# A change to a kernel

A Trainium2 kernel in raw Bass. Each change is traced through the code before it is run; then its result is given, and at the end why.

## The inputs

From the reference program:

~~~python
kernel_name = 'mk_prb_d1_jaxref_r8_56cd9b'
~~~

The reference program's inputs, by name, type and shape:

~~~text
L0_attn_query: float32 [16, 512, 128]
L0_attn_W_qkv: float32 [384, 128]
L0_attn_b_qkv: float32 [384]
L0_attn_W_out: float32 [128, 128]
L0_attn_b_out: float32 [128]
L0_attn_quantum_weights: float32 [4, 8, 8]
L0_attn_photonic_phases: float32 [16, 128]
L0_attn_entanglement_gates: float32 [3, 8, 4]
L0_attn_superposition_logits: float32 [4]
L0_ffn_Wg: float32 [128, 8]
L0_ffn_W1: float32 [8, 128, 512]
L0_ffn_b1: float32 [8, 512]
L0_ffn_W2: float32 [8, 512, 128]
L0_ffn_b2: float32 [8, 128]
~~~

## The kernel

This version passes the check below. Parts that the changes do not touch are left out, as marked.

~~~python
import math
from contextlib import ExitStack
import concourse.bass as bass
from concourse import mybir
ALU = mybir.AluOpType
ACT = mybir.ActivationFunctionType
F32 = mybir.dt.float32
BF16 = mybir.dt.bfloat16
I32 = mybir.dt.int32
U32 = mybir.dt.uint32
AX_X = mybir.AxisListType.X
P = 128
T = 4
BT = P * T
C = 128
NH = 8
HD = C // NH
# ... lines 18 to 20 left out
E = 8
HID = 512
HC = HID // P
QKV = 3 * C
# ... lines 25 to 34 left out
GROUP = 4
GT = GROUP * T
TILES = 2 * GROUP * BT // P + E - 1
# ... lines 38 to 46 left out
ABS_PARTS = [part for t in range(T)
# ... lines 48 to 50 left out
XS = 2
XN = 6
YS = 6
WS = 3
XT = 5
# ... lines 56 to 61 stand in the diff
    def value(self, k, n=None):
        return k * self.per + (self.per if n is None else n)
class Landing:
    def __init__(self, sems, dmas=1):
        self.sems, self.dmas = sems, dmas
    def of(self, k):
        return self.sems[k % len(self.sems)]
    def value(self, k):
        return (k // len(self.sems) + 1) * 16 * self.dmas
def bc_mid(ap, n):
    return ap.unsqueeze(1).to_broadcast([ap.shape[0], n, ap.shape[1]])
def bc_last(ap, n):
    return ap.unsqueeze(2).to_broadcast([ap.shape[0], ap.shape[1], n])
def build(nc, query, W_qkv, b_qkv, W_out, b_out, quantum_weights, photonic_phases, entanglement_gates,
          superposition_logits, Wg, W1, b1, W2, b2, out):
    B, S, _ = query.shape
    NB = B * S // BT
    NG = NB // GROUP
    x_dram = query.rearrange("b s c -> (b s) c")
    out_dram = out.rearrange("b s c -> (b s) c")
    w_cat = nc.dram_tensor("w_cat", [E, P, WCOLS], F32, kind="Internal").ap()
# ... lines 83 to 89 left out
    for b in range(NB):
        g, r = b // GROUP, b % GROUP
# ... lines 92 to 97 left out
    with ExitStack() as ctx:
        def sb(name, shape, dtype=F32):
            return ctx.enter_context(nc.sbuf_tensor(name, shape, dtype))
        def psum(name, shape):
            return ctx.enter_context(nc.psum_tensor(name, shape, F32))
        def sem(name):
            return ctx.enter_context(nc.semaphore(name))
        def signal(name, per=1):
            return Signal(sem(name), per)
        def landing(name, n, dmas=1):
            return Landing([sem(f"{name}_{i}") for i in range(n)], dmas)
# ... lines 109 to 111 left out
        same_expert = sb("same_expert", [P, E])
        earlier_tile = sb("earlier_tile", [P, P])
        grid = sb("grid", [1, TILES])
        w_proj = sb("w_proj", [P, QKV])
        w_gate = sb("w_gate", [P, E])
        b_parts = sb("b_parts", [96, QKV], BF16)
        pick = sb("pick", [96, P], BF16)
        w_outT = sb("w_outT", [P, C])
        b1_cols = sb("b1_cols", [P, E * HC])
# ... lines 121 to 137 left out
        eps_ln = sb("eps_ln", [P, 1])
        eps_amp = sb("eps_amp", [P, 1])
        tiny = sb("tiny", [P, 1])
        rank = sb("rank", [P, E])
        x_sb = sb("x_sb", [P, XS, T, C])
# ... lines 143 to 148 stand in the diff
        qkv = sb("qkv", [P, T, QKV])
        ss = sb("ss", [P, 2, T * 3 * NH])
        norm = sb("norm", [P, T * 3 * NH])
        rnorm = sb("rnorm", [P, T * 3 * NH])
# ... lines 153 to 157 left out
        sqx = sb("sqx", [P, 2, BT])
        sqy = sb("sqy", [P, 2, BT])
        xy1 = sb("xy1", [P, 2, 2, BT])
        x1, y1 = xy1[:, 0], xy1[:, 1]
        xy2 = sb("xy2", [P, 2, 2, BT])
        x2, y2 = xy2[:, 0], xy2[:, 1]
        z0p, z0m = xy2[:, 0], xy2[:, 1]
        sq = xy2.rearrange("p a g c -> p (a g c)")[:, 0:T * QKV].rearrange("p (t c) -> p t c", t=T)
        fxyT = sb("fxyT", [P, 2, 2, BT])
# ... lines 167 to 212 left out
        wqkv_rows = hid.rearrange("p a c n -> p (a c n)")[:, 0:QKV].rearrange("p (r c) -> p r c", r=3)
        wout_rows = hid.rearrange("p a c n -> p (a c n)")[:, QKV:QKV + C]
        b1_rows = turned[0:E * HC, 0, 0, :]
        b_in = got[0:96, 0].rearrange("p k t c -> p (k t c)")[:, 0:QKV]
        b_rest = got[0:96, 0].rearrange("p k t c -> p (k t c)")[:, 512:512 + QKV]
# ... lines 218 to 220 left out
        ps_q = psum("ps_q", [P, 4 * C])
        ps_t = psum("ps_t", [P, 512])
        ps_f = psum("ps_f", [P, 4, P])
        p_cols = ps_k[:, 0:QKV]
        ps_u = ps_t.rearrange("p (m c) -> p m c", m=2)
        weights_in = sem("weights_in")
        params_in = sem("params_in")
        bias_in = sem("bias_in")
# ... lines 229 to 236 left out
        setup_copied = sem("setup_copied")
# ... lines 238 to 240 left out
        logits_shifted = sem("logits_shifted")
        const_act = sem("const_act")
        entangle_consts = sem("entangle_consts")
# ... lines 244 to 249 stand in the diff
        rows_landed = landing("rows_landed", XT)
        y_stored = landing("y_stored", FS)
        got_landed = landing("got_landed", 2, 2 * T)
        scattered = [sem(f"scattered_{g}") for g in range(NG)]
        ln_step = signal("ln_step", T + 8)
        sd_ready = signal("sd_ready")
        xn_ready = signal("xn_ready", T)
        xT_psum = signal("xT_psum")
        xnT_ready = signal("xnT_ready")
        scores_psum = signal("scores_psum")
        scores_ready = signal("scores_ready")
# ... lines 261 to 353 left out
        def pattern_operands(k, m):
            for n, (t, kind) in enumerate(PATTERN_SETS[m]):
                q = kq[:, t, 3, :] if kind == 2 else ps_q[:, kind * C:(kind + 1) * C]
                yield (n, q.rearrange("p (i d) -> p i d", d=HD).unsqueeze(2).to_broadcast([P, NH, NH, HD]),
                       kq[:, t, kind, :].rearrange("p (j d) -> p j d", d=HD).unsqueeze(1).to_broadcast([P, NH, NH, HD]))
        def weighted_operands(k, m):
            t, c = m // 2, 2 * (m % 2)
            w = expo[:, t, c:c + 2, :].rearrange("p c (i j) -> p (c i) j", j=NH)
            w = w.unsqueeze(2).to_broadcast([P, 2 * NH, HD, NH])
            v = vT[:, k % 2, t].unsqueeze(1).to_broadcast([P, 2 * NH, HD, NH])
# ... lines 364 to 368 left out
        def weighted_slot(slot, m):
            if ("weighted", m) in PE_UNITS:
                return prod[:, slot, :].rearrange("p (j g d) -> p j g d", d=HD, j=NH)
# ... lines 372 to 377 stand in the diff
            return x_turn(n) + 2
        def rows_at(tile):
            return slice(tile % TILES * P, tile % TILES * P + P)
# ... lines 381 to 390 stand in the diff
                src = x_dram[k * BT:(k + 1) * BT, :].rearrange("(t p) c -> p t c", p=P)
                sp.dma_start(yacc[:, k % YS], src).then_inc(base_loaded.of(k), 16)
            def store(k):
                sp.wait_ge(added_step.sem, added_step.value(combine_order.index(k)))
                dst = out_dram[k * BT:(k + 1) * BT, :].rearrange("(t p) c -> p t c", p=P)
                sp.dma_start(dst, yacc[:, k % YS]).then_inc(stored.of(k), 16)
            def load_weights(n):
                g, s = n // TILES, n % TILES
                if s == 0:
                    sp.wait_ge(rows_ready.sem, rows_ready.value(g))
                    if g == 0:
                        sp.wait_ge(cat_made, 16 * (HC + 2))
                e = sp.value_load(tile_expert[0:1, g % GS, s:s + 1], min_val=0, max_val=E - 1)
                if n >= WS:
                    sp.wait_ge(turn_psum.sem, turn_psum.value(y_turn(n - WS)))
                sp.dma_start(w_tile[:, n % WS, :], w_cat[bass.ds(e, 1), :, :].rearrange("e p c -> p (e c)")
                             ).then_inc(w_landed.of(n), 16)
                sp.dma_start(b2_tile[:, n % WS, :], b2[bass.ds(e, 1), :]).then_inc(w_landed.of(n), 16)
            def load_rows(n):
                if n % TILES == 0:
                    sp.wait_ge(scattered[n // TILES], 16 * 2 * GT)
                if n >= XT:
                    sp.wait_ge(turn_copied.sem, turn_copied.value(x_turn(n - XT)))
                sp.dma_start(x_tile[:, n % XT, :], rows_in[n // TILES % GS][rows_at(n), :]).then_inc(rows_landed.of(n), 16)
# ... lines 415 to 426 stand in the diff
            sp.dma_start(wout_rows[:, 0:2 * HD], W_out[:, (NH - 2) * HD:C]).then_inc(weights_in, 16)
            sp.dma_start(wout_rows[:, 2 * HD:C], W_out[:, 0:(NH - 2) * HD]).then_inc(weights_in, 16)
            sp.dma_start(w_gate[:], Wg).then_inc(weights_in, 16)
            flat = photonic_phases.rearrange("a b -> (a b)")
            diag = flat[0:(HD - 1) * (C + 1) + 1:C + 1]
            sp.dma_start(prow[:, 0:16], diag.unsqueeze(0), allow_slow_non_contiguous=True).then_inc(params_in, 16)
# ... lines 433 to 441 stand in the diff
                sp.dma_start(dst, zeros.unsqueeze(1).to_broadcast([P, 3, ROWS // 3])).then_inc(rows_cleared, 16)
            sp.dma_start(w_cat[:, :, 0:HID], W1).then_inc(cat_made, 16)
            for c in range(HC):
                sp.dma_start(w_cat[:, :, HID + c * C:HID + (c + 1) * C],
                             W2[:, c * P:(c + 1) * P, :]).then_inc(cat_made, 16)
# ... lines 447 to 454 stand in the diff
                if exists(ln_block(k + 1)):
                    load_x(ln_block(k + 1))
                if exists(k):
# ... lines 458 to 473 left out
            for b in range(NB - YS, NB):
                sp.wait_ge(stored.of(b), stored.value(b))
        @block.tensor
        def _(pe):
            pe.wait_ge(ident_made, 2)
            pe.wait_ge(weights_in, 96)
            for r in range(3):
                last = nc.tensor.transpose(ps_t[:, r * P:(r + 1) * P], wqkv_rows[:, r, :], ident[:])
            last = nc.tensor.transpose(ps_t[:, 3 * P:4 * P], wout_rows, ident[:])
            last.then_inc(setup_psum, 1)
# ... lines 484 to 487 left out
            nc.tensor.transpose(ps_q[:, 0:E * HC], b1_rows, ident[0:E * HC, 0:E * HC]).then_inc(setup_psum, 1)
            pe.wait_ge(ones_made, 2)
            nc.tensor.matmul(ps_f[:, 0, :], ones[:], below_diag[:], start=True, stop=True).then_inc(setup_psum, 1)
            def tile_turn(n, sig):
                pe.wait_ge(rows_landed.of(n), rows_landed.value(n))
# ... lines 493 to 497 left out
            def tile_up(n):
                pe.wait_ge(turn_copied.sem, turn_copied.value(x_turn(n)))
                pe.wait_ge(w_landed.of(n), w_landed.value(n))
                if n >= 2:
                    pe.wait_ge(hidden_ready.sem, hidden_ready.value(n - 2))
                for c in range(HC):
                    last = nc.tensor.matmul(ps_h[:, n % 2, c, :], w_tile[:, n % WS, c * P:(c + 1) * P],
                                            turned[:, x_turn(n) % FS, 0, :], start=True, stop=True)
                last.then_inc(hidden_psum.sem, 1)
# ... lines 507 to 513 left out
            def tiles(k, first, last):
                for n in step_tiles.get(k, [])[first:last]:
# ... lines 516 to 525 left out
            def turn_x(k):
                pe.wait_ge(xn_ready.sem, xn_ready.value(k))
                for t in range(T):
                    last = nc.tensor.transpose(ps_t[:, t * P:(t + 1) * P], xn[:, k % XN, t, :], ident[:])
                last.then_inc(xT_psum.sem, 1)
# ... lines 531 to 537 stand in the diff
                pe.wait_ge(picked_ready.sem, picked_ready.value(g))
                if g == 0:
                    pe.wait_ge(route_consts, 2)
                m = picked.rearrange("p t e -> p (t e)")
                nc.tensor.matmul(ps_t[:, 0:P], m, ones[:], start=True, stop=True).then_inc(sums_psum.sem, 1)
            def rank_rows(g):
                m = picked.rearrange("p t e -> p (t e)")
                pe.wait_ge(sums_copied.sem, sums_copied.value(g))
                nc.tensor.matmul(ps_t[:, P:2 * P], below_diag[:], m, start=True, stop=False)
                nc.tensor.matmul(ps_t[:, P:2 * P], tile_sums[:], earlier_tile[:], start=False, stop=True)
                nc.tensor.matmul(ps_t[:, 2 * P:2 * P + E], tile_sums[:], same_expert[:],
                                 start=True, stop=True).then_inc(rank_psum.sem, 1)
            def project(k, at):
                pe.wait_ge(xnT_ready.sem, xnT_ready.value(k))
                if k == 0:
                    pe.wait_ge(setup_copied, 4)
                    pe.wait_ge(bias_split, 10)
                for t in at:
# ... lines 556 to 559 left out
                    nc.tensor.matmul(p_cols, xnT[:, k % XN, t * P:(t + 1) * P], w_proj[:], start=True, stop=False)
                    nc.tensor.matmul(p_cols, pick[:], b_parts[:], start=False, stop=True).then_inc(proj_psum.sem, 1)
            def sums(k, unit):
# ... lines 563 to 569 left out
                for j in range(NH):
                    last = nc.tensor.matmul(ps_u[:, ABS_PARTS[part].index(unit[1]), :], ident[:], prod[:, slot, j * 256:(j + 1) * 256],
                                            start=(j == 0), stop=(j == NH - 1))
                last.then_inc(pe_sum.sem, 1)
            def turn_m(k):
                pe.wait_ge(meas_ready.sem, meas_ready.value(k))
                pe.wait_ge(abs_ready.sem, abs_ready.value(k, PE_PARTS[-1] + 1))
                for t in range(T):
                    last = nc.tensor.transpose(ps_t[:, t * P:(t + 1) * P], meas[:, t, :], ident[:])
                last.then_inc(mT_psum.sem, 1)
            def project_out(k):
                pe.wait_ge(mT_ready.sem, mT_ready.value(k))
                for t in range(T):
                    at = slice(t * P, (t + 1) * P)
                    nc.tensor.matmul(ps_t[:, at], measT[:, at], w_outT[:], start=True, stop=False)
                    last = nc.tensor.matmul(ps_t[:, at], ones[0:1, :], b_out_row[:], start=False, stop=True)
                last.then_inc(o_psum.sem, 1)
            def control_tiles(k):
# ... lines 588 to 590 left out
                for g in range(2):
                    for t in range(T):
                        last = nc.tensor.transpose(ps_r[:, g, t * P:(t + 1) * P], a0[:, t, g, 0:C], ident[:])
                    last.then_inc(ct_psum.sem, 1)
            def target_tiles(k):
                for g in range(2):
                    pe.wait_ge(sq0_ready.sem, sq0_ready.value(k, g + 1))
                    for t in range(T):
                        last = nc.tensor.transpose(ps_r[:, g, t * P:(t + 1) * P], a0[:, t, g, HD:HC1], ident[:])
                    last.then_inc(ct_psum.sem, 1)
# ... lines 601 to 619 left out
            def k_operands(k, t):
# ... lines 621 to 629 left out
                at = slice(t * P, (t + 1) * P)
# ... lines 631 to 637 left out
            def q_operands(k, t):
                if t >= 1:
                    pe.wait_ge(own_prod.sem, own_prod.value(k, t))
                elif k >= 1:
                    pe.wait_ge(own_prod.sem, own_prod.value(k - 1, T))
# ... lines 643 to 656 stand in the diff
                    k_operands(k, 1)
                tiles(k, 0, 1)
                if exists(k):
                    q_operands(k, 1)
                if routed is not None:
                    if exists(o):
                        pe.wait_ge(abs_ready.sem, abs_ready.value(o, PE_PARTS[-1] + 1))
                    else:
                        pe.wait_ge(scores_ready.sem, scores_ready.value(GROUP))
# ... lines 666 to 708 left out
                if exists(j):
# ... lines 710 to 713 left out
                    turn_x(j)
                    score(j)
# ... lines 716 to 720 left out
                if exists(k):
                    if exists(j):
                        pe.wait_ge(scores_ready.sem, scores_ready.value(j))
# ... lines 724 to 732 left out
        def _(act):
            act.wait_ge(setup_psum, 1)
            act.activation(w_proj[:], ps_t[:, 0:QKV], ACT.Copy).then_inc(setup_copied, 1)
            act.activation(w_outT[:], ps_t[:, QKV:QKV + C], ACT.Copy).then_inc(setup_copied, 1)
            act.wait_ge(setup_psum, 2)
            act.activation(par[:], ps_k[:, 0:120], ACT.Copy).then_inc(setup_copied, 1)
            act.wait_ge(setup_psum, 3)
            act.activation(b1_cols[:], ps_q[:, 0:E * HC], ACT.Copy).then_inc(setup_copied, 1)
            def angle_tables():
                act.wait_ge(angles_reduced, 1)
                act.activation(sin_t, rem, ACT.Sin).then_inc(const_act, 1)
                act.activation(kk, rem, ACT.Abs).then_inc(const_act, 1)
                act.wait_ge(angles_folded, 1)
# ... lines 746 to 761 stand in the diff
                for t in range(T):
                    act.activation(xn[:, k % XN, t, :], x_sb[:, k % XS, t, :], ACT.Identity,
                                   bias=moments[:, 3, t:t + 1], scale=rstd[:, t:t + 1]).then_inc(xn_ready.sem, 1)
            def copy_xT(k):
                act.wait_ge(xT_psum.sem, xT_psum.value(k))
                if k >= XN:
                    act.wait_ge(proj_psum.sem, proj_psum.value(k - XN))
                act.activation(xnT[:, k % XN, :], ps_t[:], ACT.Copy).then_inc(xnT_ready.sem, 1)
            def copy_proj(k, at):
                if k >= 1:
                    o = k - 1
                    act.wait_ge(v_ready.sem, v_ready.value(o))
                    act.wait_ge(a0_ready.sem, a0_ready.value(o))
                    act.wait_ge(xy_turned.sem, xy_turned.value(o))
                    act.wait_ge(sq2_ready.sem, sq2_ready.value(o))
                for t in at:
                    act.wait_ge(proj_psum.sem, proj_psum.value(k, t + 1))
                    act.activation(qkv[:, t, :], p_cols, ACT.Copy).then_inc(qkv_ready.sem, 1)
                    act.activation(sq[:, t, :], p_cols, ACT.Square).then_inc(sq_ready.sem, 1)
            def norm_sqrt(k):
# ... lines 782 to 784 left out
                act.activation(norm[:], ss[:, 1, :], ACT.Sqrt).then_inc(norm_ready.sem, 1)
            def control0(k):
# ... lines 787 to 792 left out
                for z, at in ((z0p, 0), (z0m, 2)):
                    act.activation(z, sqx[:], ACT.Identity, bias=cols[:, at + 1:at + 2],
                                   scale=cols[:, at:at + 1]).then_inc(z0_ready.sem, 1)
# ... lines 796 to 806 left out
            def turn(k):
                act.wait_ge(d1_ready.sem, d1_ready.value(k))
                act.activation(x1, y2, ACT.Copy, scale=cols[:, 5:6]).then_inc(turn_made.sem, 1)
                act.activation(y1, x2, ACT.Copy, scale=cols[:, 6:7]).then_inc(turn_made.sem, 1)
# ... lines 811 to 822 left out
            def copy_sums(g):
                act.wait_ge(sums_psum.sem, sums_psum.value(g))
                act.activation(tile_sums[:], ps_t[:, 0:P], ACT.Copy).then_inc(sums_copied.sem, 1)
            def score_exp(k):
# ... lines 827 to 830 left out
                for c in range(NC):
                    act.activation(expo[:, :, c, :], below[:], ACT.Exp,
                                   scale=gain[:, c:c + 1]).then_inc(exp_ready.sem, 1)
            def amplitude(k):
                act.wait_ge(probs_step.sem, probs_step.value(k))
                act.activation(expo[:], expo[:], ACT.Sqrt, bias=eps_amp[:, 0:1]).then_inc(amp_ready.sem, 1)
            def abs_sign(k, n):
# ... lines 838 to 845 left out
                circuits = slice(c, c + 2 * len(units))
                dst = u[:, t, circuits, :]
                src = dst
                if ("weighted", units[0]) in PE_UNITS:
                    src = ps_u[:, 0:len(units), :].rearrange("p m (c e) -> p (m c) e", c=2)
                act.activation(u_sgn[:, t, circuits, :], src, ACT.Sign, bias=tiny[:, 0:1]).then_inc(sgn_ready.sem, 1)
                act.wait_ge(sgn_ready.sem, sgn_ready.value(k, n + 1))
                act.activation(dst, src, ACT.Abs).then_inc(abs_ready.sem, 1)
            def copy_turn(e, parts):
                act.wait_ge(turn_psum.sem, turn_psum.value(e))
                if e >= FS:
# ... lines 857 to 859 left out
                    if s >= 2:
                        act.wait_ge(y_stored.of(g * TILES + s - 2), y_stored.value(g * TILES + s - 2))
                act.activation(turned[:, e % FS, parts, :], ps_f[:, parts, :], ACT.Copy).then_inc(turn_copied.sem, 1)
            def gelu(n):
# ... lines 864 to 866 left out
                for c in range(HC):
                    act.activation(hid[:, n % 2, c, :], ps_h[:, n % 2, c, :], ACT.Gelu,
                                   bias=w_tile[:, n % WS, HID + HC * C + c:HID + HC * C + c + 1]).then_inc(hidden_ready.sem, 1)
            def tiles(k, first, last):
                for n in step_tiles.get(k, [])[first:last]:
                    s = n % TILES
                    if s == 0:
                        copy_turn(x_turn(n), slice(0, 1))
                        copy_turn(x_turn(n + 1), slice(0, 1))
# ... lines 876 to 878 left out
                    copy_turn(y_turn(n), slice(0 if s + 2 < TILES else 1, 2))
            def copy_mT(k):
                act.wait_ge(mT_psum.sem, mT_psum.value(k))
# ... lines 882 to 893 stand in the diff
                    copy_tile(k, 1)
                tiles(k, 0, 1)
                if routed is not None:
# ... lines 897 to 925 left out
                if exists(j):
                    ln_sd(j)
# ... lines 928 to 954 left out
        def _(pool):
# ... lines 956 to 972 left out
            pool.wait_ge(bias_in, 48)
# ... lines 974 to 981 left out
            def products(k, unit):
                n = POOL_UNITS.index(unit)
                slot_summed(pool, k, POOL_UNITS, 1, n)
                if unit[0] == "pattern":
                    pool.wait_ge(kq_copied.sem, kq_copied.value(k, PATTERN_SETS[unit[1]][-1][0] + 1))
                    for part, q, other in pattern_operands(k, unit[1]):
                        last = pool.tensor_tensor(set_of(2, part), q, other, ALU.mult)
                else:
                    pool.wait_ge(amp_ready.sem, amp_ready.value(k))
                    w, v = weighted_operands(k, unit[1])
                    dst = weighted_slot(2, unit[1])
                    n = w.shape[1] // 4
                    for part in range(4):
                        at = slice(part * n, (part + 1) * n)
                        last = pool.tensor_tensor(dst[:, at], w[:, at], v[:, at], ALU.mult)
                last.then_inc(pool_prod.sem, 1)
# ... lines 998 to 1005 left out
            def scatter(g, at):
# ... lines 1007 to 1011 left out
                for t in at:
                    j = g * GROUP + t // T
                    pool.wait_ge(xn_ready.sem, xn_ready.value(j))
                    for choice in range(2):
                        pool.indirect_dma_start(
                            out=rows_in[g % GS], out_offset=bass.IndirectOffsetOnAxis(ap=row_of[:, g % GS, choice, t:t + 1], axis=0),
                            in_=xn[:, j % XN, t % T, :], in_offset=None).then_inc(scattered[g], 16)
            def gather(k):
                g, at = k // GROUP, combine_order.index(k)
                last = (g + 1) * TILES - 1
                for n in range(last - FS + 1, last + 1):
                    pool.wait_ge(y_stored.of(n), y_stored.value(n))
                if at >= 2:
                    pool.wait_ge(added_step.sem, added_step.value(at - 2))
                for t in range(T):
                    for choice in range(2):
                        pool.indirect_dma_start(
                            out=got[:, at % 2, choice, t, :], out_offset=None, in_=rows_out[g % GS],
                            in_offset=bass.IndirectOffsetOnAxis(ap=row_of[:, g % GS, choice, k % GROUP * T + t:k % GROUP * T + t + 1],
                                                                axis=0)).then_inc(got_landed.of(at), 16)
# ... lines 1032 to 1053 left out
        def _(dve):
            steps = [0]
            def const(ins, named=None):
                if named is None:
                    steps[0] += 1
                    ins.then_inc(const_step, 1)
                    dve.wait_ge(const_step, steps[0])
                else:
                    ins.then_inc(named, 1)
                    dve.wait_ge(named, 1)
# ... lines 1064 to 1069 left out
            def angle_constants():
                dve.wait_ge(setup_copied, 3)
# ... lines 1072 to 1127 left out
                for n, turned_by in ((0, ct), (1, st)):
                    const(dve.tensor_copy(turn_row[:, n, HD:C].rearrange("p (h d) -> p h d", d=HD), bc_last(turned_by[:, 0:NT], HD)))
                    const(dve.tensor_copy(turn_row[:, n, 0:HD], turned_by[:, NT:NH].to_broadcast([P, HD])))
# ... lines 1131 to 1137 left out
                def place(name, at, of, row):
                    n = row.shape[1]
                    const(dve.tensor_tensor(mat(name)[:, at * HD:(at + n) * HD].rearrange("p (h d) -> p h d", d=HD),
                                            ident[:, of * HD:(of + n) * HD].rearrange("p (h d) -> p h d", d=HD),
                                            bc_last(row, HD), ALU.mult))
                for depth in (1, 2):
                    rows = slice(depth * NT, (depth + 1) * NT)
# ... lines 1145 to 1151 left out
            def route_constants():
                dve.wait_ge(ident_made, 2)
                dve.wait_ge(ones_made, 2)
                const(dve.tensor_reduce(same_expert[:], ident[:].rearrange("p (t e) -> p e t", e=E), AX_X, ALU.add))
                dve.tensor_tensor(earlier_tile[:].rearrange("p (t e) -> p t e", e=E),
                                  below_diag[:].rearrange("p (t e) -> p t e", e=E), bc_mid(same_expert[:], GT),
                                  ALU.mult).then_inc(route_consts, 1)
                dve.wait_ge(setup_psum, 4)
                dve.tensor_scalar(grid[:], ps_f[0:1, 0, 0:TILES], float(P), None, ALU.mult).then_inc(route_consts, 1)
# ... lines 1161 to 1192 stand in the diff
                                  ALU.add).then_inc(ss_step.sem, 1)
                dve.wait_ge(ss_step.sem, ss_step.value(k, 1))
                dve.tensor_scalar(ss[:, 1, :], ss[:, 0, :], 1e-24, None, ALU.max).then_inc(ss_step.sem, 1)
            def normalise(k):
# ... lines 1197 to 1199 left out
                dve.reciprocal(rnorm[:], rnorm[:]).then_inc(rnorm_step.sem, 1)
# ... lines 1201 to 1206 left out
                dve.tensor_tensor(a0[:, :, :, 0:C].rearrange("p t q (h d) -> p (t q) h d", d=HD),
                                  qkv[:, :, 0:2 * C].rearrange("p t (g d) -> p t g d", d=HD),
                                  rn[:, :, 0:2 * NH].unsqueeze(3).to_broadcast([P, T, 2 * NH, HD]), ALU.mult)
                last_heads = qkv[:, :, 0:2 * C].rearrange("p t (q c) -> p t q c", q=2)[:, :, :, NT * HD:C]
                last_norms = rn[:, :, 0:2 * NH].rearrange("p t (q h) -> p t q h", q=2)[:, :, :, NT]
                tt(a0[:, :, :, C:HC1], last_heads, last_norms.unsqueeze(3).to_broadcast([P, T, 2, HD]), ALU.mult, a0_ready)
                tt(vT[:, k % 2].rearrange("p t d j -> p t j d"),
                   qkv[:, :, 2 * C:QKV].rearrange("p t (g d) -> p t g d", d=HD),
                   rn[:, :, 2 * NH:3 * NH].unsqueeze(3).to_broadcast([P, T, NH, HD]), ALU.mult, v_ready)
            def value_phase(k):
# ... lines 1217 to 1223 left out
                dve.scalar_tensor_tensor(f_tmp[:, 1], vsum[:], 0.0, f_tmp[:, 0],
                                         ALU.is_lt, ALU.subtract).then_inc(phase_step.sem, 1)
# ... lines 1226 to 1229 left out
            def route(g):
# ... lines 1231 to 1237 left out
                dve.wait_ge(scores_ready.sem, scores_ready.value(GROUP * g + GROUP - 1))
# ... lines 1239 to 1249 left out
                dve.tensor_tensor(r_one[:, 2, :], second, best, ALU.subtract).then_inc(router_diff.sem, 1)
# ... lines 1251 to 1255 left out
            def route_gates(g):
                dve.wait_ge(router_exp.sem, router_exp.value(g))
                if g >= GS:
                    dve.wait_ge(added_step.sem, added_step.value((g - GS + 1) * GROUP - 1))
# ... lines 1260 to 1262 left out
                dve.reciprocal(w_one, w_two).then_inc(gates_step.sem, 1)
                dve.wait_ge(gates_step.sem, gates_step.value(g, 2))
                tt(w_two, r_one[:, 3, :], w_one, ALU.mult, gates_step)
            def row_numbers(g):
# ... lines 1267 to 1290 left out
                if g >= GS:
                    dve.wait_ge(added_step.sem, added_step.value((g - GS + 1) * GROUP - 1))
                    dve.wait_ge(w_landed.of((g - GS + 1) * TILES - 1), w_landed.value((g - GS + 1) * TILES - 1))
                dve.tensor_copy(row_of[:, g % GS, 0, :], r_one[:, 0, :]).then_inc(rows_ready.sem, 1)
                dve.tensor_copy(row_of[:, g % GS, 1, :], r_one[:, 1, :]).then_inc(rows_ready.sem, 1)
                dve.tensor_scalar(tile_expert[:, g % GS, :], r_tmp.rearrange("p a t e -> p (a t e)")[0:1, 0:TILES], 1.0, None,
                                  ALU.subtract).then_inc(rows_ready.sem, 1)
            def products(k, unit):
# ... lines 1299 to 1301 left out
                if unit[0] == "pattern":
                    dve.wait_ge(q_psum.sem, q_psum.value(k, TILE_UNITS[unit[1]] + 1))
                    dve.wait_ge(kq_copied.sem, kq_copied.value(k, TILE_UNITS[unit[1]] + 1))
                    for part, q, other in pattern_operands(k, unit[1]):
                        last = dve.tensor_tensor(set_of(slot, part), q, other, ALU.mult)
                else:
                    dve.wait_ge(amp_ready.sem, amp_ready.value(k))
                    w, v = weighted_operands(k, unit[1])
                    last = dve.tensor_tensor(weighted_slot(slot, unit[1]), w, v, ALU.mult)
                last.then_inc(own_prod.sem, 1)
            def sums(k, unit):
# ... lines 1313 to 1319 left out
                if kind == "pattern":
                    (t, _), (t2, _) = PATTERN_SETS[m]
                    dst = pat[:, t, 0:2, :] if t == t2 else pat[:, t:t2 + 1, 2, :]
                    src = prod[:, slot, :].rearrange("p (n g d) -> p n g d", n=2, d=HD)
                else:
# ... lines 1325 to 1329 left out
                    dst = u[:, t, c:c + 2, :].rearrange("p c e -> p (c e)")
                    src = prod[:, slot, :].rearrange("p (g j) -> p g j", j=NH)
                dve.tensor_reduce(dst, src, AX_X, ALU.add).then_inc(summed.sem, 1)
# ... lines 1333 to 1349 left out
            def turned_states(k):
# ... lines 1351 to 1353 left out
                for n, (dst, src, add) in enumerate(((fxT, x2, x1), (fyT, y2, y1))):
                    dve.wait_ge(turn_made.sem, turn_made.value(k, n + 1))
                    dve.scalar_tensor_tensor(dst, src, cols[:, 4:5], add, ALU.mult, ALU.add).then_inc(xy_turned.sem, 1)
# ... lines 1357 to 1378 left out
            def probabilities(k):
# ... lines 1380 to 1383 left out
                dve.reciprocal(rz[:], zsum[:]).then_inc(probs_step.sem, 1)
# ... lines 1385 to 1394 left out
            def measure(k):
# ... lines 1396 to 1399 left out
                tt(meas[:].rearrange("p t (i d) -> p t i d", d=HD), msum[:].rearrange("p t (i d) -> p t i d", d=HD),
                   phase[:, k % 2].unsqueeze(2).to_broadcast([P, T, NH, HD]), ALU.mult, meas_ready)
            def add_out(k):
                dve.wait_ge(o_psum.sem, o_psum.value(k))
                dve.wait_ge(base_loaded.of(k), base_loaded.value(k))
                tt(yacc[:, k % YS], ps_t[:].rearrange("p (t c) -> p t c", t=T), yacc[:, k % YS], ALU.add, attn_added)
            def combine(k):
                g, at = k // GROUP, combine_order.index(k)
                dve.wait_ge(got_landed.of(at), got_landed.value(at))
                dve.wait_ge(gates_step.sem, gates_step.value(g))
                dve.wait_ge(attn_added.sem, attn_added.value(k))
                for choice in range(2):
                    for t in range(T):
                        if choice == 1:
                            dve.wait_ge(added_step.sem, added_step.value(at, t + 1))
                        tile = k % GROUP * T + t
# ... lines 1416 to 1426 stand in the diff
                if exists(k):
                    products(k, ("pattern", 0))
                    sums(k, ("pattern", 0))
# ... lines 1430 to 1520 left out
~~~

## The check

Each version is built for the chip and then run in the instruction-level simulator with its race detector on. The run must end, and the outputs must be finite and agree with the reference within bounds. A version can fail by a data race, a semaphore race, a deadlock, NaN or inf, wrong values, a read of memory that it has not written, or a refusal by the build. The simulator fills memory that was never written with NaN and refuses most reads of bytes that still belong to an earlier tile.

## Change 1, to the kernel above

~~~diff
--- before.py
+++ after.py
@@ -56,6 +56,7 @@
 FS = 4
 GS = 3
 FIRST_ROWS = 10
+FIRST = GROUP + 1
 class Signal:
     def __init__(self, sem, per):
         self.sem, self.per = sem, per
@@ -143,6 +144,10 @@
         stats = sb("stats", [P, T, 6])
         moments = sb("moments", [P, 4, T])
         sd = sb("sd", [P, T])
+        stats0 = sb("stats0", [P, FIRST * T, 6])
+        moments0 = sb("moments0", [P, 4, FIRST * T])
+        sd0 = sb("sd0", [P, FIRST * T])
+        rstd0 = sb("rstd0", [P, FIRST * T])
         rstd = sb("rstd", [P, T])
         xn = sb("xn", [P, XN, T, C])
         xnT = sb("xnT", [P, XN, BT])
@@ -244,6 +249,11 @@
         consts_ready = sem("consts_ready")
         route_consts = sem("route_consts")
         x_loaded = landing("x_loaded", XS)
+        first_loaded = landing("first_loaded", FIRST)
+        first_stats = sem("first_stats")
+        first_var = sem("first_var")
+        first_sd = sem("first_sd")
+        first_moments = sem("first_moments")
         base_loaded = landing("base_loaded", YS)
         stored = landing("stored", YS)
         w_landed = landing("w_landed", WS, 2)
@@ -372,6 +382,8 @@
             return prod[:, slot, :].rearrange("p (g d j) -> p g d j", d=HD, j=NH)
         def mat(name):
             return mats[:, MATS.index(name), :]
+        def scores_at(k):
+            return ps_q[:, k * T * E:(k + 1) * T * E] if k < FIRST else ps_t[:, 0:T * E]
         def x_turn(n):
             return n // TILES * (TILES + 2) + n % TILES
         def y_turn(n):
@@ -381,10 +393,13 @@
         @block.sync
         def _(sp):
             def load_x(k):
-                if k >= XS:
+                if k >= FIRST + XS:
                     sp.wait_ge(xn_ready.sem, xn_ready.value(k - XS))
                 src = x_dram[k * BT:(k + 1) * BT, :].rearrange("(t p) c -> p t c", p=P)
-                sp.dma_start(x_sb[:, k % XS], src).then_inc(x_loaded.of(k), 16)
+                sp.dma_start(x_sb[:, k % XS], src).then_inc(x_loaded.of(k - FIRST), 16)
+            def load_first(k):
+                src = x_dram[k * BT:(k + 1) * BT, :].rearrange("(t p) c -> p t c", p=P)
+                sp.dma_start(xn[:, k], src).then_inc(first_loaded.of(k), 16)
             def load_base(k):
                 if k >= YS:
                     sp.wait_ge(stored.of(k), stored.value(k - YS))
@@ -415,12 +430,8 @@
             def store_tile(n):
                 sp.wait_ge(turn_copied.sem, turn_copied.value(y_turn(n)))
                 sp.dma_start(rows_out[n // TILES % GS][rows_at(n), :], turned[:, y_turn(n) % FS, 1, :]).then_inc(y_stored.of(n), 16)
-            for k in range(XS):
-                load_x(k)
+            load_first(0)
             qk, v_at = 2 * C, 2 * C + (NH - 2) * HD
-            for dst, src in ((slice(0, qk), slice(0, qk)), (slice(qk, qk + 2 * HD), slice(v_at, QKV)),
-                             (slice(qk + 2 * HD, QKV), slice(qk, v_at))):
-                sp.dma_start(b_in[:, dst], b_qkv[src].unsqueeze(0).to_broadcast([96, dst.stop - dst.start])).then_inc(bias_in, 16)
             sp.dma_start(wqkv_rows[:, 0:2, :], W_qkv[0:qk, :].rearrange("(r p) c -> p r c", p=P)).then_inc(weights_in, 16)
             sp.dma_start(wqkv_rows[0:2 * HD, 2, :], W_qkv[v_at:QKV, :]).then_inc(weights_in, 16)
             sp.dma_start(wqkv_rows[2 * HD:P, 2, :], W_qkv[qk:v_at, :]).then_inc(weights_in, 16)
@@ -433,9 +444,13 @@
             sp.dma_start(prow[:, 16:112], entanglement_gates.rearrange("a b c -> (a b c)").unsqueeze(0)).then_inc(params_in, 16)
             sp.dma_start(prow[:, 112:116], quantum_weights[:, 0, 0].unsqueeze(0), allow_slow_non_contiguous=True).then_inc(params_in, 16)
             sp.dma_start(prow[:, 116:120], superposition_logits.unsqueeze(0)).then_inc(params_in, 16)
+            for k in range(1, FIRST):
+                load_first(k)
+            for dst, src in ((slice(0, qk), slice(0, qk)), (slice(qk, qk + 2 * HD), slice(v_at, QKV)),
+                             (slice(qk + 2 * HD, QKV), slice(qk, v_at))):
+                sp.dma_start(b_in[:, dst], b_qkv[src].unsqueeze(0).to_broadcast([96, dst.stop - dst.start])).then_inc(bias_in, 16)
             sp.dma_start(b1_rows, b1.rearrange("e (c p) -> (e c) p", p=P)).then_inc(small_in, 16)
             sp.dma_start(b_out_row[:], b_out.unsqueeze(0)).then_inc(small_in, 16)
-            load_x(XS)
             sp.wait_ge(zeroed, 1)
             for rows in rows_in:
                 dst = rows.rearrange("(p a n) c -> p a (n c)", p=P, a=3)
@@ -447,8 +462,7 @@
             sp.wait_ge(setup_copied, 4)
             sp.dma_start(w_cat[:, :, HID + HC * C:WCOLS].rearrange("e p c -> p e c"),
                          b1_cols.rearrange("p (e c) -> p e c", e=E)).then_inc(cat_made, 16)
-            for k in range(XS + 1, GROUP + 2):
-                load_x(k)
+            load_x(FIRST)
             for k in STEPS:
                 for b in combined_at.get(k - 1, []):
                     store(b)
@@ -531,7 +545,8 @@
             def score(k):
                 pe.wait_ge(xnT_ready.sem, xnT_ready.value(k))
                 for t in range(T):
-                    last = nc.tensor.matmul(ps_t[:, t * E:(t + 1) * E], xnT[:, k % XN, t * P:(t + 1) * P], w_gate[:],
+                    at = scores_at(k)
+                    last = nc.tensor.matmul(at[:, t * E:(t + 1) * E], xnT[:, k % XN, t * P:(t + 1) * P], w_gate[:],
                                             start=True, stop=True)
                 last.then_inc(scores_psum.sem, 1)
             def sum_rows(g):
@@ -643,14 +658,14 @@
                 at = slice(t * P, (t + 1) * P)
                 nc.tensor.transpose(ps_q[:, 0:C], fxT[:, 0, at], ident[:])
                 nc.tensor.transpose(ps_q[:, C:2 * C], fyT[:, 0, at], ident[:]).then_inc(q_psum.sem, 1)
-            for j in range(GROUP + 1):
-                if j == 0:
-                    pe.wait_ge(setup_copied, 2)
-                else:
-                    pe.wait_ge(scores_ready.sem, scores_ready.value(j - 1))
+            pe.wait_ge(setup_copied, 4)
+            for j in range(2):
                 turn_x(j)
                 score(j)
             project(0, range(T))
+            for j in range(2, FIRST):
+                turn_x(j)
+                score(j)
             for k in STEPS:
                 o, n, j, far, routed = k - 1, k + 1, ln_block(k), k + 2, routed_group(k)
                 if exists(k):
@@ -746,16 +761,24 @@
                 act.activation(cos_t, kk, ACT.Sin).then_inc(const_act, 1)
                 act.wait_ge(logits_shifted, 1)
                 act.activation(sup_tmp[:, 4:8], sup_tmp[:, 0:4], ACT.Exp).then_inc(const_act, 1)
+            def first_ln_sd():
+                act.wait_ge(first_var, 1)
+                act.wait_ge(consts_ready, 1)
+                act.activation(sd0[:], moments0[:, 2], ACT.Sqrt, bias=eps_ln[:, 0:1], scale=1.0 / C).then_inc(first_sd, 1)
+            def first_layer_norm(k):
+                act.wait_ge(first_moments, 1)
+                for t in range(T):
+                    at = k * T + t
+                    act.activation(xn[:, k, t, :], xn[:, k, t, :], ACT.Identity,
+                                   bias=moments0[:, 3, at:at + 1], scale=rstd0[:, at:at + 1]).then_inc(xn_ready.sem, 1)
             def ln_sd(k):
-                act.wait_ge(ln_step.sem, ln_step.value(k, T + 6))
-                if k >= 1:
-                    act.wait_ge(ln_step.sem, ln_step.value(k - 1))
-                else:
-                    act.wait_ge(consts_ready, 1)
+                act.wait_ge(ln_step.sem, ln_step.value(k - FIRST, T + 6))
+                if k >= FIRST + 1:
+                    act.wait_ge(ln_step.sem, ln_step.value(k - FIRST - 1))
                 act.activation(sd[:], moments[:, 2], ACT.Sqrt, bias=eps_ln[:, 0:1], scale=1.0 / C).then_inc(sd_ready.sem, 1)
             def layer_norm(k):
-                act.wait_ge(ln_step.sem, ln_step.value(k))
-                act.wait_ge(x_loaded.of(k), x_loaded.value(k))
+                act.wait_ge(ln_step.sem, ln_step.value(k - FIRST))
+                act.wait_ge(x_loaded.of(k - FIRST), x_loaded.value(k - FIRST))
                 if k >= XN:
                     act.wait_ge(xT_psum.sem, xT_psum.value(k - XN))
                     act.wait_ge(scattered[(k - XN) // GROUP], 16 * 2 * GT)
@@ -882,12 +905,15 @@
                 if k >= 1:
                     act.wait_ge(o_psum.sem, o_psum.value(k - 1))
                 act.activation(measT[:], ps_t[:], ACT.Copy).then_inc(mT_ready.sem, 1)
+            first_ln_sd()
+            for j in range(2):
+                first_layer_norm(j)
+                copy_xT(j)
             angle_tables()
-            for j in range(GROUP + 1):
-                ln_sd(j)
-                layer_norm(j)
+            copy_proj(0, range(T))
+            for j in range(2, FIRST):
+                first_layer_norm(j)
                 copy_xT(j)
-            copy_proj(0, range(T))
             for k in STEPS:
                 o, n, j, far, routed = k - 1, k + 1, ln_block(k), k + 2, routed_group(k)
                 if exists(k):
@@ -1161,32 +1187,47 @@
                 dve.wait_ge(route_consts, 2)
             def tt(out_, a, b, op, sig):
                 dve.tensor_tensor(out_, a, b, op).then_inc(sig.sem, 1)
+            def first_norms():
+                for k in range(FIRST):
+                    dve.wait_ge(first_loaded.of(k), first_loaded.value(k))
+                    for t in range(T):
+                        dve.bn_stats(stats0[:, k * T + t, :], xn[:, k, t, :]).then_inc(first_stats, 1)
+                dve.wait_ge(first_stats, FIRST * T)
+                const(dve.tensor_tensor(moments0[:, 0], stats0[:, :, 1], stats0[:, :, 4], ALU.add))
+                const(dve.tensor_tensor(moments0[:, 1], stats0[:, :, 1], stats0[:, :, 4], ALU.subtract))
+                const(dve.tensor_tensor(moments0[:, 2], stats0[:, :, 2], stats0[:, :, 5], ALU.add))
+                const(dve.scalar_tensor_tensor(moments0[:, 1], moments0[:, 1], C / 4.0, moments0[:, 1], ALU.mult, ALU.mult))
+                const(dve.tensor_scalar(moments0[:, 0], moments0[:, 0], -0.5, None, ALU.mult))
+                const(dve.tensor_tensor(moments0[:, 2], moments0[:, 1], moments0[:, 2], ALU.add), first_var)
+                dve.wait_ge(first_sd, 1)
+                const(dve.reciprocal(rstd0[:], sd0[:]))
+                const(dve.tensor_tensor(moments0[:, 3], moments0[:, 0], rstd0[:], ALU.mult), first_moments)
             def layer_norm_stats(k):
-                dve.wait_ge(x_loaded.of(k), x_loaded.value(k))
-                if k >= 1:
+                dve.wait_ge(x_loaded.of(k - FIRST), x_loaded.value(k - FIRST))
+                if k >= FIRST + 1:
                     dve.wait_ge(xn_ready.sem, xn_ready.value(k - 1))
                 for t in range(T):
                     dve.bn_stats(stats[:, t, :], x_sb[:, k % XS, t, :]).then_inc(ln_step.sem, 1)
-                dve.wait_ge(ln_step.sem, ln_step.value(k, T))
+                dve.wait_ge(ln_step.sem, ln_step.value(k - FIRST, T))
                 tt(moments[:, 0], stats[:, :, 1], stats[:, :, 4], ALU.add, ln_step)
                 tt(moments[:, 1], stats[:, :, 1], stats[:, :, 4], ALU.subtract, ln_step)
                 tt(moments[:, 2], stats[:, :, 2], stats[:, :, 5], ALU.add, ln_step)
-                dve.wait_ge(ln_step.sem, ln_step.value(k, T + 3))
+                dve.wait_ge(ln_step.sem, ln_step.value(k - FIRST, T + 3))
                 dve.scalar_tensor_tensor(moments[:, 1], moments[:, 1], C / 4.0, moments[:, 1],
                                          ALU.mult, ALU.mult).then_inc(ln_step.sem, 1)
                 dve.tensor_scalar(moments[:, 0], moments[:, 0], -0.5, None, ALU.mult).then_inc(ln_step.sem, 1)
-                dve.wait_ge(ln_step.sem, ln_step.value(k, T + 5))
+                dve.wait_ge(ln_step.sem, ln_step.value(k - FIRST, T + 5))
                 tt(moments[:, 2], moments[:, 1], moments[:, 2], ALU.add, ln_step)
             def invert_sd(k):
-                dve.wait_ge(sd_ready.sem, sd_ready.value(k))
+                dve.wait_ge(sd_ready.sem, sd_ready.value(k - FIRST))
                 dve.reciprocal(rstd[:], sd[:]).then_inc(ln_step.sem, 1)
-                dve.wait_ge(ln_step.sem, ln_step.value(k, T + 7))
+                dve.wait_ge(ln_step.sem, ln_step.value(k - FIRST, T + 7))
                 tt(moments[:, 3], moments[:, 0], rstd[:], ALU.mult, ln_step)
             def keep_scores(k):
                 dve.wait_ge(scores_psum.sem, scores_psum.value(k))
                 at = k % GROUP * T
                 dve.tensor_copy(scores[:, k // GROUP % 2, at:at + T, :],
-                                ps_t[:, 0:T * E].rearrange("p (t e) -> p t e", e=E)).then_inc(scores_ready.sem, 1)
+                                scores_at(k).rearrange("p (t e) -> p t e", e=E)).then_inc(scores_ready.sem, 1)
             def norm_squares(k):
                 dve.wait_ge(sq_ready.sem, sq_ready.value(k))
                 dve.tensor_reduce(ss[:, 0, :], sq.rearrange("p t (g d) -> p (t g) d", d=HD), AX_X,
@@ -1416,11 +1457,10 @@
                         dve.scalar_tensor_tensor(yacc[:, k % YS, t, :], got[:, at % 2, choice, t, :],
                                                  gates[:, g % GS, choice, tile:tile + 1], yacc[:, k % YS, t, :],
                                                  ALU.mult, ALU.add).then_inc(added_step.sem, 1)
+            first_norms()
             angle_constants()
             route_constants()
-            for j in range(GROUP + 1):
-                layer_norm_stats(j)
-                invert_sd(j)
+            for j in range(FIRST):
                 keep_scores(j)
             for k in STEPS:
                 o, n, j, routed = k - 1, k + 1, ln_block(k), routed_group(k)
~~~

### Trace

1. Hunks in order.
 - `FIRST = GROUP + 1` = 5.
 - New SBUF: `stats0` [P,20,6], `moments0` [P,4,20], `sd0` and `rstd0` [P,20].
 - New semaphores: five `first_loaded`, plus `first_stats`, `first_var`, `first_sd`, `first_moments`.
 - `scores_at(k)`: `ps_q` columns 32k to 32k+32 for k < 5, otherwise `ps_t`.
 - SP: `load_x` indexes by k-5, `load_first` loads into `xn`, and bias loads come later.
 - PE: `score` uses `scores_at`; the prologue loses its `scores_ready` waits and splits around `project(0)`.
 - ACT: `first_ln_sd` and `first_layer_norm`; `copy_proj(0)` moves ahead of blocks 2 to 4; `ln_sd` and `layer_norm` are rebased.
 - DVE: `first_norms` goes ahead of the constants, the steady functions are rebased, and five `keep_scores` follow the constants.

2. Space and operands. The new tiles take 480+320+80+80 = 960 bytes per partition, and nine semaphores are added. Neither total can be formed from the printed lines. Every DVE and ACT operand of the new moment computations and square root is fp32 in SBUF, and each `moments0` or `stats0` slice there is [P,20]. These forms equal the old ones with 20 in place of 4.

3. Are `xn` bytes written before `bn_stats` reads them? `load_first(k)` fills `xn[:, k]` for k = 0..4, within XN = 6. DVE waits `first_loaded.of(k)` for 16 (one DMA per semaphore), the full completion count the Trainium skill's DMA page requires. This is closed by `dve.wait_ge(first_loaded.of(k), first_loaded.value(k))`.

4. ACT normalises in place. It waits only for `first_moments`, which DVE increments after `dve.wait_ge(first_stats, FIRST * T)`, that is, after 20 `bn_stats` finish, each behind its load. Both the DMA write and the DVE read therefore precede the ACT write.

5. DVE read-after-write in `first_norms`. Each unnamed `const` increments `const_step` and waits for it. The last moment waits `first_var`, and `rstd0` waits before `moments0[:, 3]`. `moments0[:, 0]` is scaled by -0.5 before use. ACT reads `moments0[:, 2]` after `first_var`, and DVE reads `sd0` after `first_sd`. The arithmetic matches the old formula, with scale 1/C in the square root. No gap is left here.

6. Deadlock in the prologue? DVE now waits `first_sd` before `angle_constants`. ACT reaches `first_ln_sd` after `setup_psum` 1 to 3. The printed PE setup waits `ident_made`, `weights_in` and later `ones_made`, which DVE itself also waits for in `route_constants`. `consts_ready` has its producer in omitted lines, so that edge cannot be proven. Nothing printed places it inside `angle_constants`.

7. ACT and PE interleaving.
 - ACT: sqrt, LN0, copy_xT0, LN1, copy_xT1, angle tables, `copy_proj(0)`, then blocks 2, 3, 4.
 - PE: after `setup_copied` 4, turn 0, score 0, turn 1, score 1, project 0, then turns 2 to 4.
 PE `turn_x(1)` needs xn 1, which ACT makes after copy_xT0; copy_xT0 needs only turn 0. `project(0)` pairs with `copy_proj(0)`. `angle_tables` needs DVE, which has passed `first_sd` and then waits only `setup_copied` 3 among printed lines. `turn_x(2)` needs xn 2, issued after the projection copies. There is no cycle.

8. `ps_t` after the removed waits. Turn j+1 overwrites `ps_t` after `score(j)` waited `xnT_ready(j)`, so copy_xT(j) has read it. The old wait protected the scores in `ps_t`; for k < 5 they are now elsewhere. Turn 0 comes after `setup_copied` 4, which covers `w_proj` and `w_outT`.

9. `ps_q`. Setup puts `b1_rows` in columns 0 to 31, and ACT copies them as the fourth `setup_copied`; PE waits for 4 before `score(0)`. Scores occupy 0:32, 32:64, up to 128:160. Each matmul is `start=True, stop=True`. A later start clears flags across the bank but not data, as the Trainium skill's PSUM page states, so earlier scores survive.

10. Does step 0 overwrite the scores in `ps_q` too soon? `q_operands(0, 0)` transposes `fxT[:, 0, at]` and `fyT[:, 0, at]` into columns 0:256 and has no `own_prod` wait. Its source is written by DVE `turned_states(0)`, issued after all five `keep_scores`, and DVE is in order. The wait that guards `fxT` is in omitted lines, but any guard of that data carries the order.

11. Does a DVE read of `ps_q` meet a PE write of `ps_q`? `keep_scores(0)` waits only `scores_psum(0)`, while `score(1)` to `score(4)` no longer wait for `scores_ready`. The columns are disjoint but the bank and quadrants are the same. The PSUM page says to guard by bank and quadrant, since a simultaneous access is a collision on silicon. No printed semaphore excludes it.

12. Can they overlap in time? DVE reaches `keep_scores(0)` only after the whole of `angle_constants` and `route_constants`, a long chain of serial `const` ops. ACT is released partway through, at `logits_shifted`, and then has eight projection activations, twelve normalising activations and three copies. PE's last scores trail those. The DVE tail covers turn rows, `place` calls for two depths and route constants. Its length is partly omitted, so separation is plausible but unproven. As byte ranges the accesses never overlap, and each read has its own `scores_psum` wait.

13. Early `copy_proj(0)`. Formerly it ran after all DVE constants, because `ln_sd` depended on them. It now writes `qkv` and `sq` (in `xy2`) during the constants. If constant scratch aliases those buffers there is a race; the alias lines are omitted, and no printed constant names them.

14. Steady loads. `load_x(5)` goes to slot 1 and semaphore 0, block 6 to slot 0 and semaphore 1. Block 7 waits `xn_ready(5)`, then reuses slot 1 and semaphore 0 with value 32. Later blocks follow the same pattern: block k waits for xn of k-2. `load_x(FIRST)` before the loop leaves block 6 as the next load, as before.

15. Steady norm. For block 5, `ln_step.value(0, T+6)` = 10 of 12. Counts begin at zero because the first five blocks no longer touch `ln_step`; `sd_ready.value(0)` = 1. Block 6 waits `xn_ready(5)` in DVE and `ln_step.value(0)` in ACT. `xn_ready` stays contiguous, with four increments per block in both paths. Slot reuse at block 6 still waits `xT_psum(0)` and `scattered[0]`.

16. Bias reorder. Three bias loads still give 48. `b_in` lies in `got`, which nothing in the prologue gathers into. `project(0)` still waits `bias_split` 10. The new PE wait for `setup_copied` 4 is met by ACT before any layer norm.

17. Weighing. No certain byte race, cycle or wrong count appears. The riskiest new access is the DVE read of `ps_q` against later scores in the same bank. The data is protected by `dve.wait_ge(scores_psum.sem, scores_psum.value(k))` and disjoint columns, while separation within the bank rests on timing. A bank-level check would make this B; hidden scratch aliases are the second risk. The forecast leans narrowly to a pass.

Verdict before the run: it passes the check (chance of passing: 58 in 100).

### Result

The version failed with a data race.

~~~text
PsumBankConflict: PSUM bank conflict (core 0): DVE READ(ps_q) and the earlier PE WRITE(ps_q) both use PSUM bank 5, partitions 0-31, and nothing orders them: the earlier instruction is PE instruction #39 and engine DVE is only synchronized with PE instructions through #19.
Prior Instruction I-3971 :  PE Matmult out=[dt.float32@ps_q_set+88:[[512, 128], [1, 8]]] in=[dt.float32@w_gate_set:[[8, 128], [1, 8]], dt.float32@xnT_set+1408:[[3072, 128], [1, 128]]] start_tensor_calc=True stop_tensor_calc=True tile_size=(128, 128) tile_position=(0, 0)  update:S[scores_psum]++1
Current Instruction I-14187 : DVE TensorCopy wait:S[scores_psum]>=1 out=[dt.float32@scores_set:[[256, 128], [1, 32]]] in=[dt.float32@ps_q_set:[[512, 128], [1, 32]]]  update:S[scores_ready]++1
~~~

## Trying a fix

Step 11 found it: the DVE read with `wait:S[scores_psum]>=1` is `keep_scores(0)`. The PE write at `ps_q` offset 88 = 2*32 + 3*8 is `score(2)`, t = 3, PE #39. DVE must await all FIRST score blocks before its first `ps_q` read.

~~~diff
--- before.py
+++ after.py
@@ -1461,4 +1461,5 @@
             angle_constants()
             route_constants()
+            dve.wait_ge(scores_psum.sem, scores_psum.value(FIRST - 1))
             for j in range(FIRST):
                 keep_scores(j)
~~~

The count becomes 5, so every prologue score write precedes the first DVE copy. No printed prologue wait on PE or ACT needs `keep_scores`, and `keep_scores(4)` already needed the same count, so no cycle is added. Step 0 writes `ps_q` from data DVE makes after the copies, likely guarded in left-out lines. The remaining risk is a second fault in the steady steps or a scratch alias that the early stop hid. Chance of passing: 85 in 100.

The patched version passed the check.

The patched version passed, so the race is gone; it was not run on a chip. The wait cures the fault: the copies of blocks 0 to 3 can no longer overlap the prologue's later scores, which share their bank, and `keep_scores(4)` needed count 5 already. The forecast's guard on step 0's writes was a guess at left-out lines; the run reported no conflict there.

## Why change 1 failed

The rule comes from the Trainium skill's PSUM page: guard by bank and quadrant, not by address. Before the change every block's scores sat in `ps_t`, and `pe.wait_ge(scores_ready.sem, scores_ready.value(j - 1))` held PE back until DVE had copied them. The change puts the scores of the first five blocks in one bank of `ps_q` and drops that wait. If the two accesses overlapped in time on a chip, that page gives a collision error and mostly wrong data for the reader. Whether they would overlap there was not run.

The trace in hindsight. Step 11 found the pair: "The columns are disjoint but the bank and quadrants are the same", and "No printed semaphore excludes it." The error is in how it was weighed. Step 12 set a guess about the length of the DVE constants against a missing order, and itself called separation "plausible but unproven". Step 17 then rested on `dve.wait_ge(scores_psum.sem, scores_psum.value(k))` and disjoint columns, though that wait orders the read only with the scores up to block k.

The check fails a version by a data race: it asks whether anything orders the accesses, not whether they are likely to coincide. A long DVE delay does not help: it only lets PE write first, which is the order the message shows, still unsynchronised.

Step 13's suspicion, constant scratch aliased with `qkv` or `sq`, concerns an order that the repair leaves unchanged. The patched version passed, so the simulator reported no such race.

To carry over. When a change packs several blocks' matmul outputs into one PSUM bank and drops the per-block hand-back wait, check that each access from another engine is ordered with every matmul write to that bank and quadrant, not only with the write of its own columns. Estimated timing does not supply that order.
